# A change to a kernel

A Trainium2 kernel in raw Bass. Each change is traced through the code before it is run; then its result is given, and at the end why.

## The inputs

From the reference program:

~~~python
kernel_name = 'mk_gnn_preln_d2_gnn_r8_91cdb6'
~~~

The reference program's inputs, by name, type and shape:

~~~text
x: float32 [6250, 128]
src: int32 [206250]
dst: int32 [206250]
edge_attr_50: float32 [206250, 50]
edge_type_3: int32 [206250]
node_type_3: int32 [6250]
L0_gnn_emb_table: float32 [3, 128]
L0_gnn_W: float32 [3, 128, 128]
L0_gnn_att_src: float32 [3, 128]
L0_gnn_att_dst: float32 [3, 128]
L0_gnn_bias: float32 [3, 128]
L1_gnn_fW1: float32 [50, 128]
L1_gnn_fb1: float32 [128]
L1_gnn_fW2: float32 [128, 128]
L1_gnn_fb2: float32 [128]
L1_gnn_dW: float32 [128, 128]
L1_gnn_db: float32 [128]
L1_gnn_uW1: float32 [128, 128]
L1_gnn_ub1: float32 [128]
L1_gnn_uW2: float32 [128, 128]
L1_gnn_ub2: float32 [128]
~~~

## The kernel

This version passes the check below. Parts that the changes do not touch are left out, as marked.

~~~python
import numpy as np
import concourse.bass as bass
from concourse import mybir
from contextlib import ExitStack
N, D, NT, RBF = 6250, 128, 3, 50
E = 206250
P = 128
CH = 6
UE = CH * P
SL = 6
NU = -(-E // (UE * SL)) * SL
TURNS = NU // SL
EP = NU * UE
W = 32
KEYS = NT * W
# ... lines 16 to 18 left out
GN = G * P
NP = TILES * P
NW = NP + W
PASSES = NP // W
ROW = 132
# ... lines 24 to 26 left out
STEP = 2.0 ** 50
# ... lines 28 to 31 left out
def gather(eng, out, table, idx, done):
    eng.indirect_dma_start(out=out, out_offset=None, in_=table[:, :],
                           in_offset=bass.IndirectOffsetOnAxis(ap=idx, axis=0)).then_inc(done, 16)
class Held:
    def __init__(self, nc, ctx):
        sb = lambda name, shape, dt=fp32: ctx.enter_context(nc.sbuf_tensor(name, shape, dt))
# ... lines 38 to 43 left out
        self.iota = c[:, 4 * P:4 * P + KEYS]
        self.kind = c[:, 4 * P + KEYS:]
        self.rows_w = sb("rows_w", [P, NT, 64])
        self.dst = sb("dst", [P, NU, CH], u16)
        self.key = sb("key", [P, NU, CH], bf16)
        self.ubase = sb("ubase", [P, NU])
        self.base = sb("base", [P, NU])
# ... lines 51 to 71 left out
def prepare(nc, h, a, acc, state, typ, table):
    with ExitStack() as ctx:
        sb = lambda name, shape, dt=fp32: ctx.enter_context(nc.sbuf_tensor("pr_" + name, shape, dt))
        pb = lambda name, n=1024: ctx.enter_context(nc.psum_tensor("pr_" + name, [P, n], fp32))
        sem = lambda name: ctx.enter_context(nc.semaphore("pr_" + name))
        raw = sb("raw", [P, NU, CH], i32)
# ... lines 78 to 80 left out
        score = sb("score", [P, 2 * NT])
# ... lines 82 to 86 left out
        (cst_in, dst_in, typ_in, w_in, att_in, emb_in, nt_in) = (sem(k) for k in "cst_in dst_in typ_in w_in att_in emb_in nt_in".split())
        x_in, out_done, rows_free = ([sem(f"{k}{s}") for s in range(2)] for k in ("x_in", "out_done", "rows_free"))
        (s_lims, s_dst, s_turned, s_cols, s_spread, s_steps, s_weights, s_score, s_const, s_filled, s_onehot, s_emb, s_stats, s_var, s_dev,
         s_inv, s_shift, s_relu, s_feat, s_turn, s_xt, s_scores, s_acc, s_as, s_begun, s_blank) = (sem(k) for k in (
# ... lines 91 to 93 left out
        def _(sp):
            def types(g):
                sp.dma_start(nt_i[:, :], a["node_type_3"][0:1, bass.ds(g * GN, GN)].to_broadcast([3, GN])).then_inc(nt_in, 16)
# ... lines 97 to 100 left out
            sp.dma_start(raw[:, :, :], a["dst"][:, :, :]).then_inc(dst_in, 16)
            sp.dma_start(x[:, 1, :, :], a["x"][1, :, :, :]).then_inc(x_in[1], 16)
            sp.dma_start(wt[:, :, :], a["w_t"][:, :, :]).then_inc(w_in, 16)
# ... lines 104 to 108 left out
            sp.wait_ge(s_dst, 2)
            sp.dma_start(raw[:, :, :], a["edge_type_3"][:, :, :]).then_inc(typ_in, 16)
# ... lines 111 to 120 left out
        def _(pool):
            pool.sem_inc(rows_free[0], 1)
            pool.sem_inc(rows_free[1], 1)
# ... lines 124 to 128 left out
            def store(g, s, count, first):
                if not first:
                    pool.wait_ge(out_done[1 - s], 16 * count)
                    pool.sem_inc(rows_free[1 - s], 1)
                pool.wait_ge(s_feat, g + 1)
                pool.wait_ge(s_as, g + 1)
                pool.dma_start(table[bass.ds(g * GN, GN), :].rearrange("(t p) r -> p t r", p=P), rows[:, s, :, :]).then_inc(out_done[s], 16)
# ... lines 136 to 141 left out
        def _(pe):
# ... lines 143 to 161 left out
            pe.wait_ge(w_in, 16)
# ... lines 163 to 173 left out
            last.then_inc(s_turned, 1)
            turn(0, 0)
            embeddings(1)
            pe.wait_ge(s_score, 1)
# ... lines 178 to 197 left out
        def _(act):
            def finish_group(g, s):
                act.wait_ge(s_xt, g + 1)
                nc.scalar.copy(acc[:, :, bass.ds(g * GN, GN)], xt[:, :].unsqueeze(1).to_broadcast([P, NT, GN])).then_inc(s_acc, 1)
                act.wait_ge(s_scores, g + 1)
                nc.scalar.copy(rows[:, s, :, D:D + NT], ps_s[:, 8:8 + NT * G].rearrange("p (t k) -> p t k", k=NT)).then_inc(s_as, 1)
            def group(g, s, first):
                act.wait_ge(s_var, g + 1)
                nc.scalar.activation(dev[:, :], moments[:, :, 1], ACT.Sqrt, bias=eps[:, :]).then_inc(s_dev, 1)
# ... lines 207 to 216 left out
        def _(dve):
            def normalised(g, s, count, first):
# ... lines 219 to 221 left out
                nc.vector.tensor_tensor(rows[:, s, :, 0:D], relu[:, :, :], ps_e[:, 0:GN].rearrange("p (t f) -> p t f", t=G), ALU.add).then_inc(s_feat, 1)
            def turned(g, first):
                dve.wait_ge(s_turn, g + 1)
                if not first:
                    dve.wait_ge(s_acc, g)
                    dve.wait_ge(s_scores, g)
                nc.vector.tensor_copy(xt[:, :], ps_x[:, 0:GN]).then_inc(s_xt, 1)
            def group(g, s, count, before, first=False):
# ... lines 230 to 234 left out
                nc.vector.tensor_scalar(nt1h[:, :], nt_i[:, :], h.kind[0:3, :], None, ALU.is_equal).then_inc(s_onehot, 1)
# ... lines 236 to 240 left out
                dve.sem_inc(s_begun, 1)
# ... lines 242 to 247 left out
                nc.vector.scalar_tensor_tensor(out=shift[:, :], in0=moments[:, :, 0], scalar=-1.0, in1=inv[:, :],
                                               op0=ALU.mult, op1=ALU.mult).then_inc(s_shift, 1)
# ... lines 250 to 258 left out
            nc.vector.tensor_reduce(out=lim[:, 0, :], in_=raw[:, :, :], op=ALU.min, axis=AX.X).then_inc(s_dst, 1)
            nc.vector.tensor_reduce(out=lim[:, 1, :], in_=raw[:, :, :], op=ALU.max, axis=AX.X).then_inc(s_lims, 1)
            nc.vector.tensor_copy(h.dst[:, :, :], raw[:, :, :]).then_inc(s_dst, 1)
            dve.wait_ge(s_weights, 1)
            nc.vector.tensor_copy(score[:, :], ps_s[:, 0:2 * NT]).then_inc(s_score, 1)
            dve.wait_ge(s_score, 1)
            dve.wait_ge(s_blank, 1)
            nc.vector.tensor_copy(h.rows_w[:, :, 0], score[:, NT:2 * NT])
            nc.vector.tensor_tensor(h.rows_w[:, :, 32], score[:, 0:NT], score[:, NT:2 * NT], ALU.add)
            group(1, 1, 0, (0, 0, True))
            dve.wait_ge(s_turned, 1)
# ... lines 270 to 273 left out
            nc.vector.tensor_copy(typ[:, :, :], raw[:, :, :])
# ... lines 275 to 280 left out
            nc.vector.tensor_copy(h.ubase[:, :], ps_l[:, 0:NU]).then_inc(s_steps, 1)
            dve.wait_ge(s_steps, 1)
            nc.vector.tensor_tensor(span[:, :], ps_l[:, 512:512 + NU], h.ubase[:, :], ALU.subtract).then_inc(s_steps, 1)
# ... lines 284 to 287 left out
            nc.vector.tensor_scalar(h.wide[:, :], top[:, :], W - 0.5, None, ALU.is_gt).then_inc(s_steps, 1)
            dve.wait_ge(s_steps, 4)
            nc.vector.tensor_scalar(h.narrow[:, :], h.wide[:, :], -1.0, 1.0, ALU.mult, ALU.add)
            nc.vector.tensor_scalar(h.passes[:, :], h.wide[:, :], PASSES - 1.0, 1.0, ALU.mult, ALU.add)
            turned(g, False)
STEPS = 8
def start_pass(nc, dve, h, r, steps, key_ready, begun, rel, typ=None, less_key=None):
    done = [0]
    def link(ins):
        done[0] += 1
        ins.then_inc(steps, 1)
        dve.wait_ge(steps, r * STEPS + done[0])
    link(nc.vector.tensor_tensor(h.base[:, :], h.ubase[:, :], h.narrow[:, :].to_broadcast([P, NU]), ALU.mult))
    link(nc.vector.tensor_tensor(h.base[:, :], h.base[:, :], h.sweep[:, :].to_broadcast([P, NU]), ALU.add))
    nc.vector.tensor_copy(h.base_i[:, :], h.base[:, :])
    link(nc.vector.tensor_tensor(rel, h.dst[:, :, :], h.base[:, :].unsqueeze(2).to_broadcast([P, NU, CH]), ALU.subtract))
    link(nc.vector.scalar_tensor_tensor(out=h.sweep[:, :], in0=h.wide[:, :], scalar=float(W), in1=h.sweep[:, :], op0=ALU.mult, op1=ALU.add))
    link(nc.vector.tensor_scalar(h.key[:, :, :], rel, -0.5, None, ALU.is_gt))
    link(nc.vector.scalar_tensor_tensor(out=h.key[:, :, :], in0=rel, scalar=W - 0.5, in1=h.key[:, :, :], op0=ALU.is_lt, op1=ALU.mult))
    if typ is not None:
        link(nc.vector.scalar_tensor_tensor(out=rel, in0=typ[:, :, :], scalar=float(W), in1=rel, op0=ALU.mult, op1=ALU.add))
    link(nc.vector.scalar_tensor_tensor(out=rel, in0=rel, scalar=1.0, in1=h.key[:, :, :], op0=ALU.add, op1=ALU.mult))
    if typ is None:
        done[0] += 1
        dve.sem_inc(steps, 1)
    assert done[0] == STEPS
    if less_key is not None:
        nc.vector.tensor_scalar(less_key, rel, -1.0, -STEP, ALU.add, ALU.mult).then_inc(key_ready, 1)
    else:
        nc.vector.tensor_scalar(h.key[:, :, :], rel, -1.0, None, ALU.add).then_inc(key_ready, 1)
    dve.wait_ge(key_ready, r + 1)
    dve.sem_inc(begun, 1)
def pass_count(eng, h):
    return eng.value_load(h.passes[0:1, 0:1], min_val=1, max_val=PASSES)
def bases(nc, engine, h, first, count):
    return nc.values_load_multi_w_load_instructions(h.base_i[0:1, bass.ds(first, count)], engines=[engine],
                                                    min_val=0, max_val=N,
                                                    skip_runtime_bounds_check_because="a destination is a node, a padding edge's is N")[1]
# ... lines 326 to 329 left out
LOAD = 3
LOADS = SL // LOAD
def first_indices(sp, a, idx, idx_in):
    for v in range(LOADS):
        sp.dma_start(idx[v][:, :], a["src"][v, :, 0:P // 2, :]).then_inc(idx_in[v], 16)
def load_indices(sp, a, h, idx, idx_in, gathered, landed, also=lambda r, i, v: None):
    def read(r, i, v):
        for s in range(v * LOAD, v * LOAD + LOAD):
            sp.wait_ge(gathered[s % XS], GI * (PER * (r * TURNS + i) + s // XS + 1))
    passes = pass_count(sp, h)
    with sp.Fori(0, passes) as r:
        with sp.Fori(0, TURNS - 1) as i:
            for v in range(LOADS):
                also(r, i, v)
                read(r, i, v)
                sp.dma_start(idx[v][:, :],
                             a["src"][bass.ds((i + 1) * LOADS + v, 1), :, 0:P // 2, :].rearrange("u o p c -> (u o) p c")).then_inc(idx_in[v], 16)
        for v in range(LOADS):
            also(r, TURNS - 1, v)
            read(r, TURNS - 1, v)
            sp.dma_start(idx[v][:, :], a["src"][v, :, 0:P // 2, :]).then_inc(idx_in[v], 16)
# ... lines 351 to 364 stand in the diff
XS = 6
PER = SL // XS
GI = 16 * CH
def attention_edges(nc, h, a, acc, state, typ, table, den, project):
    with ExitStack() as ctx:
        sb = lambda name, shape, dt=fp32: ctx.enter_context(nc.sbuf_tensor("ae_" + name, shape, dt))
        pb = lambda name, n=512: ctx.enter_context(nc.psum_tensor("ae_" + name, [P, n], fp32))
        sem = lambda name: ctx.enter_context(nc.semaphore("ae_" + name))
        idx = [sb(f"idx{v}", [P, LOAD * CH], i32) for v in range(LOADS)]
        xg = sb("xg", [P, XS, CH, ROW])
        oh3, pick = sb("oh3", [P, CH, NT], bf16), sb("pick", [P, CH, NT])
        sc = sb("sc", [P, 2, CH])
        less_key = sb("less_key", [P, NU, CH])
        off = sb("off", [P, 2, CH, KEYS], bf16)
        e = sb("e", [P, 3, CH * KEYS])
        by_chunk = [e[:, q, :].rearrange("p (c k) -> p c k", c=CH) for q in range(3)]
        by_half = [e[:, q, :].rearrange("p (h k) -> p h k", h=2) for q in range(3)]
        rel = e[:, :, :].rearrange("p a k -> p (a k)")[:, 0:NU * CH].rearrange("p (u c) -> p u c", c=CH)
        upper = sb("upper", [P, CH * KEYS])
        high, high_k = sb("high", [P, KEYS]), sb("high_k", [KEYS, 1])
        rise = sb("rise", [64, 2, KEYS])
        ps_tz, ps_c, ps_m = pb("ps_tz"), pb("ps_c"), pb("ps_m")
        ps_a = [pb(f"ps_a{b}") for b in range(2)]
        ps_y = pb("ps_y", 1024)
        ps_z = ps_tz[:, P:P + KEYS]
        HALF = CH // 2 * KEYS
        scores = ps_y[:, :].rearrange("p (h k) -> p h k", h=2)[:, :, 0:HALF]
# ... lines 392 to 402 stand in the diff
        def kv(ap):
            return ap.rearrange("p (t n) -> p t n", t=NT)
        @block.sync
        def _(sp):
            first_indices(sp, a, idx, idx_in)
            project.load(sp, a)
            load_indices(sp, a, h, idx, idx_in, gathered, landed)
            sp.wait_ge(merged, 1)
            for t in range(NT):
                sp.dma_start(den[:, t, :], state[64:65, t, 0:NP].rearrange("o (p c) -> o p c", p=P)).then_inc(den_out, 16)
# ... lines 413 to 419 stand in the diff
            with act.Fori(0, GROUPS) as g:
                for t in range(NT):
                    act.wait_ge(row_ps, g * NT + t + 1)
                    for k in range(2):
                        last = nc.scalar.copy(state[0:64, t, bass.ds(g * GN + k * (GN // 2), GN // 2)], row_banks[t][k][0:64, 0:GN // 2])
                    last.then_inc(row_out, 1)
            with act.Fori(0, pass_count(act, h)) as r:
                def exps(n, s):
                    act.wait_ge(s_sub, n)
                    nc.scalar.activation(e[:, s % 3, :], e[:, s % 3, :], ACT.Exp).then_inc(s_e, 1)
                def rescales(n):
                    act.wait_ge(s_less, n)
                    nc.scalar.activation(rescale, rescale, ACT.Exp).then_inc(s_rescale, 1)
                def uppers(n):
                    act.wait_ge(s_masked, n)
                    nc.scalar.activation(upper[:, :].rearrange("p (h k) -> p h k", h=2), scores, ACT.Relu, scale=1.0 - SLOPE).then_inc(s_upper, 1)
                def raw(n, s, fresh):
                    if not fresh:
                        act.wait_ge(s_leaky, n - 1)
                    act.wait_ge(s_dst, n)
                    act.wait_ge(s_score, n)
                    for c in range(CH):
                        last = nc.scalar.activation(scores[:, c // 3, c % 3 * KEYS:(c % 3 + 1) * KEYS], ps_c[:, 0:KEYS], ACT.Identity,
                                                    bias=sc[:, s % 2, c:c + 1])
                    last.then_inc(s_raw, 1)
# ... lines 445 to 452 stand in the diff
                        lag1, lag2 = not (first and s < 1), not (first and s < 2)
                        if lag2:
                            rescales(n - 2)
                        if lag1:
                            uppers(n - 1)
                        if lag2:
                            exps(n - 2, s - 2)
                        elsewhere(s, i * SL + s)
                        raw(n, s, first and s == 0)
                act.wait_ge(key_ready, r + 1)
                turns(act, turn)
                n = (r + 1) * NU
                rescales(n - 1)
                uppers(n)
                exps(n - 1, SL - 2)
                rescales(n)
                exps(n, SL - 1)
        @block.tensor
        def _(pe):
            pe.sem_inc(xg_free, XS)
            with pe.Fori(0, GROUPS) as g:
                for t in range(NT):
                    pe.wait_ge(row_out, g * NT + t + 1)
                    for k in range(2):
                        last = nc.tensor.matmul(row_banks[t][k][0:64, 0:GN // 2], h.rows_w[:, t, :],
                                                acc[:, t, bass.ds(g * GN + k * (GN // 2), GN // 2)], start=True, stop=True)
# ... lines 479 to 481 left out
            pe.wait_ge(rise_zero, 1)
            with pe.Fori(0, pass_count(pe, h)) as r:
                def sums(n, s, fresh):
                    pe.wait_ge(s_e, n)
                    if not fresh:
                        pe.wait_ge(s_den, n - 2)
                    for c in range(CH):
                        last = nc.tensor.matmul(ps_a[s % 2][:, 0:KEYS], xg[:, s % XS, c, 0:D], by_chunk[s % 3][:, c, :], start=(c == 0), stop=(c == CH - 1))
                    last.then_inc(xg_free, 1)
                def totals(n, s, chunks):
                    for c in chunks:
                        last = nc.tensor.matmul(ps_a[s % 2][64:65, KEYS:2 * KEYS], h.ones[:, 0:1], by_chunk[s % 3][:, c, :], start=(c == 0), stop=(c == CH - 1))
                    if CH - 1 in chunks:
                        last.then_inc(s_sum, 1)
                def turned(n):
                    pe.wait_ge(s_high, n)
                    nc.tensor.transpose(ps_tz[0:KEYS, 0:P], high[:, :], h.ident).then_inc(s_turned, 1)
                def targets(n, base, fresh):
                    if not fresh:
                        pe.wait_ge(s_raw, n - 1)
                    nc.tensor.matmul(kv(ps_c[:, 0:KEYS]), h.ones[0:1, :], state[0:1, :, bass.ds(base, W)], start=True, stop=True).then_inc(s_dst, 1)
                def highest_row(n):
                    pe.wait_ge(s_highk, n)
                    nc.tensor.matmul(ps_z[0:65, 0:KEYS], high_k[:, :].to_broadcast([KEYS, 65]), h.ident[0:KEYS, 0:KEYS],
                                     start=True, stop=True).then_inc(s_z, 1)
                def maxima(n):
                    pe.wait_ge(s_rise, n)
                    nc.tensor.matmul(ps_m[:, 0:2 * KEYS], h.less_row32[0:64, :], rise[:, :, :].rearrange("p a k -> p (a k)"),
                                     start=True, stop=True).then_inc(s_less, 1)
                def turn(i, first):
                    base = bases(nc, mybir.EngineType.PE, h, i * SL, SL)
                    for s in range(SL):
# ... lines 514 to 523 left out
                        targets(n, base[s], first and s == 0)
                        if lag2:
                            sums(n - 2, s - 2, first and s < 4)
                        if lag1:
                            turned(n - 1)
                pe.wait_ge(key_ready, r + 1)
                pe.sem_inc(begun, 1)
                turns(pe, turn)
                n = (r + 1) * NU
# ... lines 533 to 535 left out
                sums(n - 1, SL - 2, False)
                turned(n)
                highest_row(n)
                totals(n - 1, SL - 2, range(CH))
                maxima(n)
                sums(n, SL - 1, False)
                totals(n, SL - 1, range(CH))
        @block.vector
        def _(dve):
            nc.vector.memset(rise[:, :, :], 0.0).then_inc(rise_zero, 1)
            with dve.Fori(0, pass_count(dve, h)) as r:
                def types(unit):
                    of = typ[:, bass.ds(unit, 1), :].rearrange("p o c -> p (o c)")
                    nc.vector.tensor_tensor(oh3[:, :, :], of.unsqueeze(2).to_broadcast([P, CH, NT]),
                                            h.iota[:, 0:NT].unsqueeze(1).to_broadcast([P, CH, NT]), ALU.is_equal).then_inc(s_oh, 1)
                def score(n, s, i):
                    dve.wait_ge(gathered[s % XS], GI * (PER * (r * TURNS + i) + s // XS + 1))
                    dve.wait_ge(s_oh, n)
                    nc.vector.tensor_tensor(pick[:, :, :], oh3[:, :, :], xg[:, s % XS, :, D:D + NT], ALU.mult).then_inc(s_pick, 1)
# ... lines 555 to 561 stand in the diff
                def leaky(n, s):
                    dve.wait_ge(s_upper, n)
                    nc.vector.scalar_tensor_tensor(out=by_half[s % 3], in0=scores, scalar=SLOPE, in1=upper[:, :].rearrange("p (h k) -> p h k", h=2),
                                                   op0=ALU.mult, op1=ALU.add).then_inc(s_leaky, 1)
                def highest(n, s):
                    dve.wait_ge(s_leaky, n)
                    nc.vector.tensor_reduce(out=high[:, :], in_=by_chunk[s % 3].rearrange("p c k -> p k c"), op=ALU.max, axis=AX.X).then_inc(s_high, 1)
# ... lines 569 to 585 stand in the diff
                                            ALU.add).then_inc(s_sub, 1)
# ... lines 587 to 604 stand in the diff
                    if weigh:
                        highest_key(n - 2)
                    if look:
# ... lines 608 to 614 stand in the diff
                        subtract(n - 2, s - 2)
                    if merge:
                        add_sums(n - 3, s - 3, base(3))
                    if weigh:
                        scale(n - 2, base(2), fresh and s == 2)
                    if chain:
                        leaky(n - 1, s - 1)
                        highest(n - 1, s - 1)
                def turn(i, first):
                    back = 0 if first else 3
                    base = bases(nc, mybir.EngineType.DVE, h, i * SL - back, SL - 1 + back)
                    for s in range(SL):
                        step((r * TURNS + i) * SL + s + 1, s, i, i * SL + s, lambda k: base[s + back - k],
                             [k for k in range(4) if not first or k <= s], first)
                start_pass(nc, dve, h, r, steps, key_ready, begun, rel, typ, less_key[:, :, :])
                with dve.If(r < 1), dve.Fori(0, GROUPS) as g:
                    dve.wait_ge(row_out, NT * g + 2 * NT)
                    own = state[32:33, :, bass.ds(g * GN, GN)]
                    nc.vector.scalar_tensor_tensor(out=own, in0=own, scalar=SLOPE, in1=own, op0=ALU.mult, op1=ALU.max).then_inc(row_max, 1)
                turns(dve, turn)
# ... lines 635 to 641 stand in the diff
    def __init__(self, nc, ctx):
        sb = lambda name, shape: ctx.enter_context(nc.sbuf_tensor("pj_" + name, shape, fp32))
        self.w, self.dw = sb("w", [P, NT, D]), sb("dw", [P, D])
        self.loaded = ctx.enter_context(nc.semaphore("pj_loaded"))
    def load(self, sp, a):
        sp.dma_start(self.w[:, :, :], a["L0_gnn_W"].rearrange("t i o -> i t o")).then_inc(self.loaded, 16)
        sp.dma_start(self.dw[:, :], a["L1_gnn_dW"][:, :]).then_inc(self.loaded, 16)
class Sources:
    def __init__(self, nc, ctx):
        self.idx = [ctx.enter_context(nc.sbuf_tensor(f"ce_idx{v}", [P, LOAD * CH], i32)) for v in range(LOADS)]
        self.idx_in = [ctx.enter_context(nc.semaphore(f"ce_idx_in{v}")) for v in range(LOADS)]
HALVES = ((0, 4), (4, G))
def finish_attention(nc, h, a, acc, den, rden, table, y, project, sources):
    with ExitStack() as ctx:
        sb = lambda name, shape, dt=fp32: ctx.enter_context(nc.sbuf_tensor("fa_" + name, shape, dt))
        pb = lambda name: ctx.enter_context(nc.psum_tensor("fa_" + name, [P, 1024], fp32))
        sem = lambda name: ctx.enter_context(nc.semaphore("fa_" + name))
        r, bias, total, db = sb("r", [P, NT, NP // P]), sb("bias", [P, NT, D]), sb("total", [P, 2, D]), sb("db", [P, D])
        inv_den, att = sb("inv_den", [P, 2, NT, GN]), sb("att_sum", [P, 2, NT, GN])
        x, relu, hd = sb("x", [P, 3, G, D]), sb("relu", [P, 2, G, D]), sb("hd", [P, 2, G, D])
# ... lines 662 to 664 left out
        ps_o, ps_h, ps_m = [pb(f"ps_o{s}") for s in range(2)], pb("ps_h"), pb("ps_m")
        x_in, d_in, stored = ([sem(f"{k}{s}") for s in range(n)] for k, n in (("x_in", 3), ("d_in", 2), ("stored", 2)))
        (s_inverted, rden_out, biases_in, epsilon, s_bias, s_xb, s_att, s_out, s_x1, s_stats, s_var,
         s_dev, s_inv, s_shift, s_relu, s_y, s_turned, s_ht, s_hd, s_hdc) = (sem(k) for k in (
             "inverted rden_out biases_in eps bias xb att out x1 stats var dev inv shift relu y "
             "turned ht hd hdc").split())
        block = ctx.enter_context(nc.Block())
        @block.sync
        def _(sp):
            def load_den(g):
                if g > 1:
                    sp.wait_ge(s_att, g - 1)
                sp.dma_start(inv_den[:, g % 2, :, :], rden[:, g * GN:(g + 1) * GN].rearrange("(o t) n -> o t n", o=1).to_broadcast([P, NT, GN])).then_inc(d_in[g % 2], 16)
# ... lines 678 to 681 left out
            sp.dma_start(bias[:, :, :], a["L0_gnn_bias"].rearrange("(o t) f -> o t f", o=1).to_broadcast([P, NT, D])).then_inc(biases_in, 16)
            sp.dma_start(db[:, :], a["L1_gnn_db"].rearrange("(o f) -> o f", o=1).to_broadcast([P, D])).then_inc(biases_in, 16)
# ... lines 684 to 688 left out
            first_indices(sp, a, sources.idx, sources.idx_in)
# ... lines 690 to 695 left out
        def _(pool):
            def add_bias(g):
                pool.wait_ge(x_in[g % 3], 16 * (g // 3) + 16)
                nc.gpsimd.tensor_tensor(x[:, g % 3, :, :], x[:, g % 3, :, :], total[:, 1, :].unsqueeze(1).to_broadcast([P, G, D]), ALU.add).then_inc(s_xb, 1)
            def add_relu(g):
                for k in range(2):
                    pool.wait_ge(s_relu, 2 * g + k + 1)
                nc.gpsimd.tensor_tensor(y[:, g, :, :], x[:, g % 3, :, :], relu[:, g % 2, :, :], ALU.add).then_inc(s_y, 1)
            def store(g):
                pool.wait_ge(s_hdc, g + 1)
                pool.dma_start(table[g * GN:(g + 1) * GN, :].rearrange("(t p) r -> p t r", p=P), hd[:, g % 2, :, :]).then_inc(stored[g % 2], 16)
            pool.wait_ge(s_bias, 2)
# ... lines 708 to 719 left out
        def _(pe):
# ... lines 721 to 732 left out
            def turn(g):
                for k, (a0, a1) in enumerate(HALVES):
# ... lines 735 to 739 left out
                    last.then_inc(s_turned, 1)
# ... lines 741 to 760 left out
        def _(act):
            act.wait_ge(epsilon, 1)
            for g in range(GROUPS):
                act.wait_ge(s_var, g + 1)
                nc.scalar.activation(dev[:, :], moments[:, :, 1], ACT.Sqrt, bias=eps[:, :]).then_inc(s_dev, 1)
# ... lines 766 to 768 left out
                for a0, a1 in HALVES:
                    for j in range(a0, a1):
                        last = nc.scalar.activation(relu[:, g % 2, j, :], x[:, g % 3, j, :], ACT.Relu, bias=shift[:, j:j + 1], scale=inv[:, j:j + 1])
                    last.then_inc(s_relu, 1)
                for k, (a0, a1) in enumerate(HALVES):
                    act.wait_ge(s_turned, 2 * g + k + 1)
# ... lines 775 to 778 left out
        def _(dve):
            def normalise_sums(g):
# ... lines 781 to 783 left out
                nc.vector.tensor_tensor(att[:, g % 2, :, :], acc[:, :, g * GN:(g + 1) * GN], inv_den[:, g % 2, :, :], ALU.mult).then_inc(s_att, 1)
            def store_messages(g):
# ... lines 786 to 788 left out
                nc.vector.tensor_tensor(hd[:, g % 2, :, :], ps_m[:, 0:GN].rearrange("p (t f) -> p t f", t=G),
                                        db[:, :].unsqueeze(1).to_broadcast([P, G, D]), ALU.add).then_inc(s_hdc, 1)
            def group(g):
# ... lines 792 to 794 left out
                nc.vector.tensor_tensor(xf, xf, ps_o[g % 2][:, 0:GN], ALU.add).then_inc(s_x1, 1)
# ... lines 796 to 806 left out
                nc.vector.scalar_tensor_tensor(out=shift[:, :], in0=moments[:, :, 0], scalar=-1.0, in1=inv[:, :],
                                               op0=ALU.mult, op1=ALU.mult).then_inc(s_shift, 1)
# ... lines 809 to 812 left out
            nc.vector.reciprocal(r[:, :, :], den[:, :, :]).then_inc(s_inverted, 1)
            nc.vector.memset(eps[:, :], EPS).then_inc(epsilon, 1)
            dve.wait_ge(biases_in, 32)
            nc.vector.tensor_tensor(total[:, 0, :], bias[:, 0, :], bias[:, 1, :], ALU.add).then_inc(s_bias, 1)
            dve.wait_ge(s_bias, 1)
            nc.vector.tensor_tensor(total[:, 1, :], total[:, 0, :], bias[:, 2, :], ALU.add).then_inc(s_bias, 1)
            normalise_sums(0)
            normalise_sums(1)
            for g in range(GROUPS):
                group(g)
            store_messages(GROUPS - 1)
def convolution_edges(nc, h, a, acc, update, table, sources):
    with ExitStack() as ctx:
        sb = lambda name, shape, dt=fp32: ctx.enter_context(nc.sbuf_tensor("ce_" + name, shape, dt))
        pb = lambda name, n=1024: ctx.enter_context(nc.psum_tensor("ce_" + name, [P, n], fp32))
        sem = lambda name: ctx.enter_context(nc.semaphore("ce_" + name))
        H = UE // 2
        fw1, fb1, fw2, fb2 = sb("fw1", [RBF, D]), sb("fb1", [D, 1]), sb("fw2", [D, D]), sb("fb2", [P, D])
        xg = sb("xg", [P, XS, CH, D])
        ea = sb("ea", [RBF, LOADS, LOAD * UE])
        hid = sb("hid", [P, 2, UE])
        msg = sb("msg", [P, 3, CH, D])
        hot = sb("hot", [P, 3, CH, W])
        rel = sb("rel", [P, NU, CH])
        ps_h = pb("ps_h")
        ps_f = [pb(f"ps_f{b}") for b in range(2)]
        ps_a = [pb(f"ps_a{b}", 512) for b in range(2)]
# ... lines 840 to 847 stand in the diff
            sp.dma_start(fw1[:, :], a["L1_gnn_fW1"][:, :]).then_inc(w_in, 16)
            sp.dma_start(fb1[:, :], a["L1_gnn_fb1"].rearrange("(f o) -> f o", o=1)).then_inc(w_in, 16)
            sp.dma_start(fw2[:, :], a["L1_gnn_fW2"][:, :]).then_inc(w_in, 16)
            sp.dma_start(fb2[:, :], a["L1_gnn_fb2"].rearrange("(o f) -> o f", o=1).to_broadcast([P, D])).then_inc(w_in, 16)
            update.load(sp, a)
            def attributes(r, i, v):
                sp.wait_ge(s_hid, (r * TURNS + i) * SL + LOAD * (v + 1))
                sp.dma_start(ea[:, v, :],
                             a["edge_attr_50"][:, 0:10, bass.ds((i * LOADS + v) * LOAD * UE, LOAD * UE)]).then_inc(ea_in[v], 16)
            load_indices(sp, a, h, sources.idx, sources.idx_in, gathered, sem_landed, attributes)
        @block.scalar
        def _(act):
            act.wait_ge(w_in, 64)
            with act.Fori(0, pass_count(act, h)) as r:
                def turn(i, first):
                    for s in range(SL):
                        n, b = (r * TURNS + i) * SL + s + 1, s % 2
                        act.wait_ge(s_hid, n + XS)
                        if not (first and s < 2):
                            act.wait_ge(s_flt, n - 2)
                        nc.scalar.activation(hid[:, b, :].rearrange("p (k e) -> p k e", k=2), ps_h[:, :].rearrange("p (k e) -> p k e", k=2)[:, :, 0:H],
                                             ACT.Silu, bias=fb1[:, :]).then_inc(s_act, 1)
# ... lines 870 to 876 stand in the diff
            pe.wait_ge(w_in, 64)
            with pe.Fori(0, pass_count(pe, h)) as r:
                def filters(n, s, fresh):
                    b = s % 2
                    pe.wait_ge(s_act, n)
                    if not fresh:
                        pe.wait_ge(s_msg, n - 2 + XS)
                    for c in range(CH):
                        last = nc.tensor.matmul(ps_f[b][:, c * D:(c + 1) * D], hid[:, b, c * P:(c + 1) * P], fw2[:, :], start=True, stop=True)
                    last.then_inc(s_flt, 1)
                def sums(n, s, fresh):
                    if not fresh:
                        pe.wait_ge(s_acc, n - 2)
                    pe.wait_ge(s_msg, n + XS)
                    for c in range(CH):
                        last = nc.tensor.matmul(ps_a[s % 2][:, 0:W], msg[:, s % 3, c, :], hot[:, s % 3, c, :], start=(c == 0), stop=(c == CH - 1))
                    last.then_inc(s_sum, 1)
                def turn(i, first):
                    for s in range(SL):
                        n = (r * TURNS + i) * SL + s + 1
                        if not (first and s < 1):
                            pe.wait_ge(s_act, n - 1)
# ... lines 899 to 902 left out
                            last = nc.tensor.matmul(ps_h[:, k * 512:k * 512 + H], fw1[:, :], ea[:, s // LOAD, q:q + H], start=True, stop=True)
                        last.then_inc(s_hid, 1)
                        if not (first and s < 1):
                            filters(n - 1, (s - 1) % SL, first and s < 3)
                        if not (first and s < 3):
                            sums(n - 3, (s - 3) % SL, first and s < 5)
                turns(pe, turn)
                n = (r + 1) * NU
                filters(n, SL - 1, False)
                for s in range(3):
                    sums(n - 2 + s, SL - 3 + s, False)
        @block.vector
        def _(dve):
            dve.sem_inc(s_msg, XS)
            nc.vector.memset(h.sweep[:, :], 0.0).then_inc(cleared, 1)
            nc.vector.memset(acc[:, :], 0.0).then_inc(cleared, 1)
            dve.wait_ge(cleared, 2)
            dve.wait_ge(w_in, 64)
            with dve.Fori(0, pass_count(dve, h)) as r:
# ... lines 922 to 928 stand in the diff
                    nc.vector.tensor_tensor(filt, filt, fb2[:, :].unsqueeze(1).to_broadcast([P, CH, D]), ALU.add).then_inc(s_bias, 1)
                    dve.wait_ge(s_bias, n)
                    dve.wait_ge(gathered[s % XS], GI * count)
                    nc.vector.tensor_tensor(msg[:, s % 3, :, :], filt, xg[:, s % XS, :, :], ALU.mult).then_inc(s_msg, 1)
                def merge(n, s, base, fresh):
                    dve.wait_ge(s_sum, n)
                    if not fresh:
                        dve.wait_ge(s_acc, n - 1)
                    win = bass.ds(base, W)
                    nc.vector.tensor_tensor(acc[:, win], acc[:, win], ps_a[s % 2][:, 0:W], ALU.add).then_inc(s_acc, 1)
                def turn(i, first):
                    back = 0 if first else 4
                    base = bases(nc, mybir.EngineType.DVE, h, i * SL - back, SL - 4 + back)
                    for s in range(SL):
                        t = r * TURNS + i
                        n, v = t * SL + s + 1, (s - 1) % SL
                        if not (first and s < 4):
                            merge(n - 4, (s - 4) % SL, base[s + back - 4], first and s == 4)
# ... lines 947 to 949 left out
                start_pass(nc, dve, h, r, steps, key_ready, begun, rel[:, :, :])
                turns(dve, turn)
                n = (r + 1) * NU
                base = bases(nc, mybir.EngineType.DVE, h, NU - 4, 4)
                merge(n - 3, SL - 4, base[0], False)
                one_hot(NU - 1, SL - 1)
                messages(n, SL - 1, PER * TURNS * (r + 1))
                for s in range(1, 4):
                    merge(n - 3 + s, SL - 4 + s, base[s], False)
                dve.wait_ge(s_acc, n)
class Update:
    def __init__(self, nc, ctx):
        sb = lambda name, shape: ctx.enter_context(nc.sbuf_tensor("up_" + name, shape, fp32))
        self.w1, self.b1, self.w2, self.b2 = sb("w1", [D, D]), sb("b1", [D, 1]), sb("w2", [D, D]), sb("b2", [P, D])
        self.loaded = ctx.enter_context(nc.semaphore("up_loaded"))
    def load(self, sp, a):
# ... lines 966 to 968 left out
        sp.dma_start(self.b2[:, :], a["L1_gnn_ub2"].rearrange("(o f) -> o f", o=1).to_broadcast([P, D])).then_inc(self.loaded, 16)
def finish(nc, h, acc, update, y, out):
    with ExitStack() as ctx:
        sb = lambda name, shape, dt=fp32: ctx.enter_context(nc.sbuf_tensor("fi_" + name, shape, dt))
        pb = lambda name: ctx.enter_context(nc.psum_tensor("fi_" + name, [P, 1024], fp32))
        sem = lambda name: ctx.enter_context(nc.semaphore("fi_" + name))
        hid = sb("hid", [P, 2, GN])
        ps_u, ps_y = [pb(f"ps_u{s}") for s in range(2)], [pb(f"ps_y{s}") for s in range(2)]
        (out_done, s_u, s_hid, s_v, s_bias, s_y) = (sem(k) for k in "out_done u hid v bias y".split())
# ... lines 978 to 987 left out
        def _(pe):
            def first_product(g, s):
                for k in range(2):
                    last = nc.tensor.matmul(ps_u[s][:, k * 512:k * 512 + half], update.w1[:, :],
                                            acc[:, bass.ds(g * GN + k * half, half)], start=True, stop=True)
                last.then_inc(s_u, 1)
            def second_product(g, s, fresh):
                pe.wait_ge(s_hid, g + 1)
                if not fresh:
                    pe.wait_ge(s_y, g - 1)
                for j in range(G):
                    last = nc.tensor.matmul(ps_y[s][:, j * P:(j + 1) * P], hid[:, s, j * P:(j + 1) * P], update.w2[:, :], start=True, stop=True)
# ... lines 1000 to 1011 left out
        def _(act):
            act.wait_ge(update.loaded, 64)
            def hidden(g, s, fresh):
# ... lines 1015 to 1017 left out
                nc.scalar.activation(hid[:, s, :].rearrange("p (k n) -> p k n", k=2), ps_u[s][:, :].rearrange("p (k n) -> p k n", k=2)[:, :, 0:half],
                                     ACT.Silu, bias=update.b1[:, :]).then_inc(s_hid, 1)
# ... lines 1020 to 1026 left out
        def _(dve):
            dve.wait_ge(update.loaded, 64)
            def add_bias(g):
                of = y[:, bass.ds(g, 1), :, :].rearrange("p o t f -> p (o t) f")
                nc.vector.tensor_tensor(of, of, update.b2[:, :].unsqueeze(1).to_broadcast([P, G, D]), ALU.add).then_inc(s_bias, 1)
            def add_update(g, s):
                dve.wait_ge(s_v, g + 1)
                dve.wait_ge(s_bias, g + 1)
                of = y[:, bass.ds(g, 1), :, :].rearrange("p o t f -> p (o t f)")
                nc.vector.tensor_tensor(of, of, ps_y[s][:, 0:GN], ALU.add).then_inc(s_y, 1)
# ... lines 1037 to 1042 left out
def program(nc, a, out):
# ... lines 1044 to 1046 left out
    with ExitStack() as ctx:
        h = Held(nc, ctx)
        sums = ctx.enter_context(nc.sbuf_tensor("sums", [P, NT, NW], fp32))
        den = ctx.enter_context(nc.sbuf_tensor("den", [P, NT, NP // P], fp32))
        project, sources = Project(nc, ctx), Sources(nc, ctx)
        with nc.sbuf_tensor("state", [P, NT, NW], fp32) as state, nc.sbuf_tensor("typ", [P, NU, CH], bf16) as typ:
# ... lines 1053 to 1089 left out
~~~

## The check

Each version is built for the chip and then run in the instruction-level simulator with its race detector on. The run must end, and the outputs must be finite and agree with the reference within bounds. A version can fail by a data race, a semaphore race, a deadlock, NaN or inf, wrong values, a read of memory that it has not written, or a refusal by the build. The simulator fills memory that was never written with NaN and refuses most reads of bytes that still belong to an earlier tile.

## Change 1, to the kernel above

~~~diff
--- before.py
+++ after.py
@@ -351,14 +351,13 @@
     for v in range(LOADS):
         sp.wait_ge(idx_in[v], 16 * (passes * TURNS + 1))
     sp.sem_inc(landed, 1)
-def gather_units(pool, h, table, xg, width, idx, idx_in, gathered, xg_free, pool_turn):
+def gather_units(pool, h, table, xg, width, idx, idx_in, gathered, xg_free):
     with pool.Fori(0, pass_count(pool, h)) as r:
         with pool.Fori(0, TURNS) as i:
             for s in range(SL):
                 if s % LOAD == 0:
                     pool.wait_ge(idx_in[s // LOAD], 16 * (r * TURNS + i + 1))
                 pool.wait_ge(xg_free, (r * TURNS + i) * SL + s + 1)
-                pool.sem_inc(pool_turn, 1)
                 for c in range(CH):
                     k = s % LOAD * CH + c
                     gather(pool, xg[:, s % XS, c, 0:width], table, idx[s // LOAD][:, k:k + 1], gathered[s % XS])
@@ -392,11 +391,11 @@
         less_max, rescale = ps_m[:, 0:KEYS], ps_m[:, KEYS:2 * KEYS]
         idx_in = [sem(f"idx_in{v}") for v in range(LOADS)]
         gathered = [sem(f"gathered{s}") for s in range(XS)]
-        landed, xg_free, pool_turn, steps, key_ready, begun, rise_zero = (
-            sem(k) for k in "landed xg_free pool_turn steps key_ready begun rise_zero".split())
-        (s_oh, s_pick, s_score, s_off, s_dst, s_raw, s_masked, s_upper, s_leaky, s_high, s_turned, s_highk, s_z, s_new, s_rise, s_max,
-         s_less, s_rescale, s_sub, s_e, s_sum, s_scaled, s_dscaled, s_acc, s_den) = (sem("s_" + k) for k in (
-             "oh pick score off dst raw masked upper leaky high turned highk z new rise max less rescale sub e sum scaled dscaled acc den").split())
+        landed, xg_free, steps, key_ready, begun, rise_zero = (
+            sem(k) for k in "landed xg_free steps key_ready begun rise_zero".split())
+        (s_oh, s_pick, s_score, s_dst, s_raw, s_masked, s_upper, s_leaky, s_high, s_turned, s_highk, s_z, s_new, s_rise,
+         s_less, s_rescale, s_sub, s_e, s_sum, s_den) = (sem("s_" + k) for k in (
+             "oh pick score dst raw masked upper leaky high turned highk z new rise less rescale sub e sum den").split())
         row_ps, row_out, row_max, merged, den_out = (sem(k) for k in "row_ps row_out row_max merged den_out".split())
         row_banks = (ps_a[0][:, :], ps_a[1][:, :]), (ps_y[:, 0:512], ps_y[:, 512:1024]), (ps_c[:, :], ps_m[:, :])
         block = ctx.enter_context(nc.Block())
@@ -413,7 +412,7 @@
             sp.wait_ge(den_out, 16 * NT)
         @block.gpsimd
         def _(pool):
-            gather_units(pool, h, table, xg, ROW, idx, idx_in, gathered, xg_free, pool_turn)
+            gather_units(pool, h, table, xg, ROW, idx, idx_in, gathered, xg_free)
         @block.scalar
         def _(act):
             act.sem_inc(row_out, NT)
@@ -445,8 +444,7 @@
                 def elsewhere(s, unit):
                     keys = less_key[:, bass.ds(unit, 1), :].rearrange("p o c -> p (o c)")
                     for c in range(CH):
-                        last = nc.scalar.activation(off[:, s % 2, c, :], h.iota, ACT.Square, bias=keys[:, c:c + 1], scale=STEP)
-                    last.then_inc(s_off, 1)
+                        nc.scalar.activation(off[:, s % 2, c, :], h.iota, ACT.Square, bias=keys[:, c:c + 1], scale=STEP)
                 def turn(i, first):
                     for s in range(SL):
                         n = (r * TURNS + i) * SL + s + 1
@@ -555,7 +553,6 @@
                     dve.wait_ge(s_pick, n)
                     nc.vector.tensor_reduce(out=sc[:, s % 2, :], in_=pick[:, :, :], op=ALU.add, axis=AX.X).then_inc(s_score, 1)
                 def mask(n, s):
-                    dve.wait_ge(s_off, n)
                     dve.wait_ge(s_raw, n)
                     nc.vector.scalar_tensor_tensor(out=scores, in0=off[:, s % 2, :, :].rearrange("p (h c) k -> p h (c k)", h=2), scalar=-1.0,
                                                    in1=scores, op0=ALU.mult, op1=ALU.add).then_inc(s_masked, 1)
@@ -569,17 +566,15 @@
                 def highest_key(n):
                     dve.wait_ge(s_turned, n)
                     nc.vector.tensor_reduce(out=high_k[:, :], in_=ps_tz[0:KEYS, 0:P], op=ALU.max, axis=AX.X).then_inc(s_highk, 1)
-                def raise_max(n, base, fresh):
+                def raise_max(n, base):
                     m = state[32:33, :, bass.ds(base, W)]
                     new, fall = rise[32:33, 0, :], rise[32:33, 1, :]
-                    if not fresh:
-                        dve.wait_ge(s_max, n - 1)
                     dve.wait_ge(s_z, n)
                     nc.vector.tensor_tensor(kv(new), kv(ps_z[32:33, 0:KEYS]), m, ALU.max).then_inc(s_new, 1)
                     dve.wait_ge(s_new, n)
                     nc.vector.tensor_tensor(kv(fall), kv(new), m, ALU.subtract).then_inc(s_rise, 1)
                     dve.wait_ge(s_rise, n)
-                    nc.vector.tensor_tensor(m, m, kv(new), ALU.max).then_inc(s_max, 1)
+                    nc.vector.tensor_tensor(m, m, kv(new), ALU.max)
                 def subtract(n, s):
                     dve.wait_ge(s_rescale, n)
                     nc.vector.tensor_tensor(by_chunk[s % 3], by_chunk[s % 3], less_max.unsqueeze(1).to_broadcast([P, CH, KEYS]),
@@ -587,18 +582,14 @@
                 def scale(n, base, fresh):
                     win = bass.ds(base, W)
                     if not fresh:
-                        dve.wait_ge(s_acc, n - 1)
-                    nc.vector.tensor_tensor(acc[:, :, win], acc[:, :, win], kv(rescale), ALU.mult).then_inc(s_scaled, 1)
-                    if not fresh:
                         dve.wait_ge(s_den, n - 1)
-                    nc.vector.tensor_tensor(state[64:65, :, win], state[64:65, :, win], kv(ps_m[64:65, KEYS:2 * KEYS]), ALU.mult).then_inc(s_dscaled, 1)
+                    nc.vector.tensor_tensor(acc[:, :, win], acc[:, :, win], kv(rescale), ALU.mult)
+                    nc.vector.tensor_tensor(state[64:65, :, win], state[64:65, :, win], kv(ps_m[64:65, KEYS:2 * KEYS]), ALU.mult)
                 def add_sums(n, s, base):
                     b = s % 2
                     win = bass.ds(base, W)
-                    dve.wait_ge(s_scaled, n)
                     dve.wait_ge(s_sum, n)
-                    nc.vector.tensor_tensor(acc[:, :, win], acc[:, :, win], kv(ps_a[b][:, 0:KEYS]), ALU.add).then_inc(s_acc, 1)
-                    dve.wait_ge(s_dscaled, n)
+                    nc.vector.tensor_tensor(acc[:, :, win], acc[:, :, win], kv(ps_a[b][:, 0:KEYS]), ALU.add)
                     nc.vector.tensor_tensor(state[64:65, :, win], state[64:65, :, win], kv(ps_a[b][64:65, KEYS:2 * KEYS]), ALU.add).then_inc(s_den, 1)
                 def step(n, s, i, unit, base, stages, fresh):
                     look, chain, weigh, merge = (k in stages for k in range(4))
@@ -608,7 +599,7 @@
                         types(unit)
                         score(n, s, i)
                     if weigh:
-                        raise_max(n - 2, base(2), fresh and s == 2)
+                        raise_max(n - 2, base(2))
                     if chain:
                         mask(n - 1, s - 1)
                     if weigh:
@@ -635,7 +626,6 @@
                 base = bases(nc, mybir.EngineType.DVE, h, NU - 3, 3)
                 for s in range(3):
                     step((r + 1) * NU + s + 1, s, None, None, lambda k: base[s + 3 - k], range(s + 1, 4), False)
-                dve.wait_ge(s_acc, (r + 1) * NU)
                 dve.wait_ge(s_den, (r + 1) * NU)
             dve.sem_inc(merged, 1)
 class Project:
@@ -840,8 +830,8 @@
         sem_landed = sem("landed")
         gathered = [sem(f"gathered{s}") for s in range(XS)]
         ea_in = [sem(f"ea_in{v}") for v in range(LOADS)]
-        (w_in, pool_turn, steps, key_ready, begun, cleared, s_hid, s_act, s_flt, s_bias, s_hot, s_msg, s_sum, s_acc) = (
-            sem("c_" + k) for k in "w_in pool_turn steps key_ready begun cleared hid act flt bias hot msg sum acc".split())
+        (w_in, steps, key_ready, begun, cleared, s_hid, s_act, s_flt, s_bias, s_msg, s_sum, s_acc) = (
+            sem("c_" + k) for k in "w_in steps key_ready begun cleared hid act flt bias msg sum acc".split())
         block = ctx.enter_context(nc.Block())
         @block.sync
         def _(sp):
@@ -870,7 +860,7 @@
                 turns(act, turn)
         @block.gpsimd
         def _(pool):
-            gather_units(pool, h, table, xg, D, sources.idx, sources.idx_in, gathered, s_msg, pool_turn)
+            gather_units(pool, h, table, xg, D, sources.idx, sources.idx_in, gathered, s_msg)
         @block.tensor
         def _(pe):
             pe.sem_inc(s_hid, XS)
@@ -922,7 +912,7 @@
                 def one_hot(unit, s):
                     keys = h.key[:, bass.ds(unit, 1), :].rearrange("p o c -> p (o c)")
                     nc.vector.tensor_tensor(hot[:, s % 3, :, :], h.iota[:, 0:W].unsqueeze(1).to_broadcast([P, CH, W]),
-                                            keys.unsqueeze(2).to_broadcast([P, CH, W]), ALU.is_equal).then_inc(s_hot, 1)
+                                            keys.unsqueeze(2).to_broadcast([P, CH, W]), ALU.is_equal)
                 def messages(n, s, count):
                     filt = ps_f[s % 2][:, 0:CH * D].rearrange("p (c f) -> p c f", c=CH)
                     dve.wait_ge(s_flt, n)
~~~

### Trace

1. Hunks in order.
   - `gather_units` loses its `pool_turn` parameter and the `sem_inc` before the gathers.
   - The attention semaphore list drops `pool_turn`, `s_off`, `s_max`, `s_scaled`, `s_dscaled` and `s_acc`. The name string shrinks to match, and the call loses an argument.
   - `elsewhere` no longer increments after writing `off`; `mask` drops `wait_ge(s_off, n)`.
   - `raise_max` drops `wait_ge(s_max, n - 1)`, the increment on the `m` write (`state[32:33]`) and its `fresh` argument.
   - `scale` drops the `s_acc` wait and both increments, and moves the `s_den` wait ahead of the `acc` multiply.
   - `add_sums` drops the waits on `s_scaled` and `s_dscaled` and the `s_acc` increment.
   - The call of `raise_max` follows; the tail drops its `s_acc` wait.
   - The convolution drops `pool_turn` and `s_hot`, with their increments.

2. Names. The attention tuple has 20 targets: oh, pick, score, dst, raw, masked, upper, leaky, high, turned, highk, z, new, rise, less, rescale, sub, e, sum, den. The string has the same 20 in order. The convolution tuple has 12 targets and 12 names. Its `s_acc` remains. No printed line uses a removed name; lines 514-523, 899-902 and 947-949 are left out and not guessed at.

3. `pool_turn`. Could the gathers depend on it? They are held by `idx_in[s // LOAD]` and by `xg_free` at `(r * TURNS + i) * SL + s + 1`, both kept. No printed wait names `pool_turn`. For unit 1 Pool needs `xg_free >= 1`, and `pe.sem_inc(xg_free, XS)` gives 6. Nothing is lost.

4. `off`, write to read. ACT runs `elsewhere(s, ...)`, then `raw(n, ...)`, whose last activation increments `s_raw`. ScalarE's queue is strict FIFO in the Trainium skill's PSUM page, and updates attached to an instruction fire at its completion. The passing form already lets one increment on `last` cover six activations. `mask` at unit 1 waits `s_raw >= 1`, later on ACT than the six `off[:, 0]` writes. The opposite direction: ACT rewrites `off[:, 0]` for unit 3 after `raw(2)`, which waited `s_leaky >= 1`, and `leaky(1)` follows `mask(1)` on DVE. Both directions hold, in a middle turn too.

5. DVE order in one step, from the printed calls: `highest_key(n-2)`, `types`/`score(n)`, `raise_max(n-2)`, `mask(n-1)`, `subtract(n-2)`, `add_sums(n-3)`, `scale(n-2)`, `leaky(n-1)`, `highest(n-1)`. `highest` opens with `dve.wait_ge(s_leaky, n)`, a wait on a DVE instruction issued after `scale` and after the `m` write. With FIFO completion it covers everything before it, including instructions without an increment. It exists only where `chain` is in the stages.

6. The `m` write. Does the next `raise_max` read a landed `m`? Step 3 runs `raise_max(1)`, later `leaky(2)`, and waits `s_leaky >= 2`; step 4 then runs `raise_max(2)`. In the tail, s=0 has stages 1,2,3: `raise_max(NU-1)`, then `leaky(NU)` and its wait. s=1 runs `raise_max(NU)`. The last `m` write is followed by nothing that reads row 32 until later in the next pass, behind the `start_pass` waits. Removing `s_max` is harmless.

7. `scale`, upper side. At s=3 of the first turn `add_sums(1)` runs, then `scale(2)` waits `s_den >= 1`. The `s_den` increment sits on the denominator add, after the `acc` add, so it covers both. At s=2 `fresh` skips the wait and no sum precedes. Tail s=1 waits `s_den >= NU-1`, set by `add_sums(NU-1)` just before. No deadlock and no stale read here.

8. `add_sums`, after `scale` of the same unit. The windows are the same: `base(2)` in one step is `base(3)` in the next. In steady state, `scale(1)` is in step 3, `highest(2)` waits `s_leaky >= 2`, and `add_sums(1)` is in step 4. That is covered. Tail s=0: `scale(NU-1)`, `leaky(NU)`, wait `s_leaky >= NU`; then s=1 `add_sums(NU-1)`. Also covered.

9. Tail s=1 has `range(2, 4)`, so `chain` is false. Its DVE work ends with `add_sums(NU-1)`, wait `s_den >= NU-1`, then `scale(NU)`: a multiply into `acc[:, :, win]`, then one into `state[64:65, :, win]`, neither with an increment. Tail s=2 has `range(3, 4)`: only `add_sums(NU)`, with `dve.wait_ge(s_sum, n)`. Does `s_sum >= NU` imply `scale(NU)` finished? It comes from PE `totals(NU)`, which follows `s_e >= NU`. That comes from ACT `exps(NU)`, released by `s_sub >= NU`. The `s_sub` increment is on DVE `subtract(NU)`, issued before `scale(NU)`. PE's `s_den >= NU-2` is earlier still. No path leaves `scale(NU)`.

10. So `acc[:, :, win]` is written by the multiply and read by the add with no wait between, and `state[64:65, :, win]` likewise. The Trainium skill's VectorE page says the DRAIN does not make a same-engine read-after-write safe. It also reports that one intervening DVE op removed the stale read: the den multiply lies between the `acc` pair, and the `acc` add between the `state` pair. The chip may thus give right numbers, but that is timing, not ordering. The same page says AWS's compiler wants a semaphore for such a pair. The removed `s_scaled` and `s_dscaled` waits were that semaphore, and this happens in every pass.

11. Final waits: `s_den >= (r+1)*NU` covers the last `acc` add, issued before the den add. PE's reuse of `ps_a` waits `s_den >= n-2`, which is unchanged. PE's overwrite of `ps_m` by `maxima(n)` waits `s_rise`, issued on DVE after `scale(n-1)`. All hold.

12. Convolution `hot`: `one_hot` precedes `messages` of the same unit in the printed tail, and PE `sums` waits `s_msg >= n + XS`, raised by a later DVE instruction. The turn's own order stands in left-out lines 947-949.

13. Weighing: every removal but one is covered by a later FIFO increment. The exception is the drain of each attention pass, `scale(NU)` into `add_sums(NU)`, a read-after-write on `acc` and `state` row 64 that no semaphore orders. It is the same on every schedule, so a race detector should report it. The reservation is the intervening instruction and the long PE path, which may make it look settled in time. Forecast: a data race.

Verdict before the run: it fails with a data race (chance of passing: 27 in 100).

### Result

The version failed with a data race.

~~~text
RaceCondition: Single-core race (core 0)
READ(sums) without proper synchronization with prior op WRITE(sums) which is DVE instruction #4217, but this READ is only synchronized with DVE instructions through #4216.
Prior Instruction I-2734 : DVE TensorTensor out=[dt.float32@sums_set:R[DVE_tmp_2737][[18912, 128], [6304, 3], [1, 32]]] in=[dt.float32@sums_set:R[DVE_tmp_2737][[18912, 128], [6304, 3], [1, 32]], dt.float32@ae_ps_m_set+96:[[512, 128], [1, 96]]] op=AluOpType.mult 
Current Instruction I-2747 : DVE TensorTensor wait:S[ae_s_sum]>=R[DVE_tmp_2660] out=[dt.float32@sums_set:R[DVE_tmp_2737][[18912, 128], [6304, 3], [1, 32]]] in=[dt.float32@sums_set:R[DVE_tmp_2737][[18912, 128], [6304, 3], [1, 32]], dt.float32@ae_ps_a1_set:[[512, 128], [1, 96]]] op=AluOpType.add 
~~~

## Trying a fix

Steps 9 and 10 found it: I-2734, #4217, is the `acc` multiply of `scale(NU)`; I-2747, the add from `ps_a1`, is ordered only through #4216. A repair can signal `scale`'s second multiply, covering both, and make `add_sums` wait for it.

~~~diff
--- before.py
+++ after.py
@@ -395,6 +395,6 @@
             sem(k) for k in "landed xg_free steps key_ready begun rise_zero".split())
         (s_oh, s_pick, s_score, s_dst, s_raw, s_masked, s_upper, s_leaky, s_high, s_turned, s_highk, s_z, s_new, s_rise,
-         s_less, s_rescale, s_sub, s_e, s_sum, s_den) = (sem("s_" + k) for k in (
-             "oh pick score dst raw masked upper leaky high turned highk z new rise less rescale sub e sum den").split())
+         s_less, s_rescale, s_sub, s_e, s_sum, s_dscaled, s_den) = (sem("s_" + k) for k in (
+             "oh pick score dst raw masked upper leaky high turned highk z new rise less rescale sub e sum dscaled den").split())
         row_ps, row_out, row_max, merged, den_out = (sem(k) for k in "row_ps row_out row_max merged den_out".split())
         row_banks = (ps_a[0][:, :], ps_a[1][:, :]), (ps_y[:, 0:512], ps_y[:, 512:1024]), (ps_c[:, :], ps_m[:, :])
@@ -585,9 +585,10 @@
                         dve.wait_ge(s_den, n - 1)
                     nc.vector.tensor_tensor(acc[:, :, win], acc[:, :, win], kv(rescale), ALU.mult)
-                    nc.vector.tensor_tensor(state[64:65, :, win], state[64:65, :, win], kv(ps_m[64:65, KEYS:2 * KEYS]), ALU.mult)
+                    nc.vector.tensor_tensor(state[64:65, :, win], state[64:65, :, win], kv(ps_m[64:65, KEYS:2 * KEYS]), ALU.mult).then_inc(s_dscaled, 1)
                 def add_sums(n, s, base):
                     b = s % 2
                     win = bass.ds(base, W)
                     dve.wait_ge(s_sum, n)
+                    dve.wait_ge(s_dscaled, n)
                     nc.vector.tensor_tensor(acc[:, :, win], acc[:, :, win], kv(ps_a[b][:, 0:KEYS]), ALU.add)
                     nc.vector.tensor_tensor(state[64:65, :, win], state[64:65, :, win], kv(ps_a[b][64:65, KEYS:2 * KEYS]), ALU.add).then_inc(s_den, 1)
~~~

`scale(n)` always precedes `add_sums(n)` on DVE and raises `s_dscaled` once per unit, so the wait for `n` is met in every pass. The increment on the second multiply also covers the first, and both adds follow the wait. The tuple and the string both grow to 21 names. The remaining risk is another removed wait that this race hid, perhaps in a left-out line; the printed orders of `m`, `off` and `hot` hold. Chance of passing: 90 in 100.

The patched version passed the check.

The run confirms that the signal from `scale`'s second multiply closes the reported race and that no other fault shows in the check; the patched version was not run on a chip. The patch cures the fault. It gives up one part of the change, the removal of `s_dscaled`, and its wait runs for every unit although outside the drain the `s_leaky` wait already orders the pair. The printed code shows no other place to mend.

## Why change 1 failed

The deciding rule is the checker's: a read of bytes that the same engine wrote needs a wait or an explicit drain that covers the write. The Trainium skill's VectorE page agrees that the DRAIN does not make a same-engine read-after-write safe. Before the change the waits on `s_scaled` and `s_dscaled` gave that cover in every `add_sums`. Harm on a chip is unclear: that page measured one intervening DVE op as enough to remove the stale read, and each pair has one.

The trace in hindsight. Step 9 decided it. The message names the `acc` pair; step 10's `state` row 64 pair is not named, but the patched version's wait covers both. The patched version also lacks `pool_turn`, `s_off`, `s_max`, `s_scaled`, the attention `s_acc` and `s_hot`, which settles steps 3, 4, 6, 7 and 12 for the checker. Step 12 rested partly on left-out lines.

To carry over. When same-engine waits are removed because a later stage's wait covers them, run the pipeline's tail step by step with its stage list, and check that the covering stage still runs between each write and the next read of those bytes.
